# Hashed n-gram embedding, capped attention and a routed top-2 expert layer

A Trainium2 kernel in raw Bass, and a series of changes to it. Each change is traced through the code, then its result is given.

The kernel gathers hashed n-gram embeddings, projects them, applies an attention layer with capped scores, and routes every token to two of 32 experts. The expert phase walks 96 tiles of 128 rows as a software pipeline through `steps`, which unrolls a prologue, runs a hardware loop and unrolls an epilogue. In step j the tensor engine runs the gate matmuls of tile j into `bank[u % 2]`, the second matmul of tile j-2 into `bank[6 + w]` and the transpose of tile j+2, while the scalar engine stages `wr` for tile j+2 and computes Silu of tile j into `sg`. The vector engine writes `hhT` for tile j-1, copies `yy` for tile j-3, then copies `xgT` and writes `pair_i` for tile j+1; the sync engine loads `xg` and the gpsimd engine scatters `yy`. Counting semaphores order the engines; the Trainium skill ("PSUM — Partial Sum Buffer") states that an increment attached to an engine instruction fires on completion and that the vector queue is strict FIFO, so the count of a later vector instruction covers the earlier ones.

## The inputs

The reference program's inputs, by name, type and shape:

~~~text
x: int32 [16, 256]
L0_tok_emb_2: float32 [25000, 128]
L0_tok_emb_3: float32 [25000, 128]
L0_tok_emb_4: float32 [25000, 128]
L0_tok_proj_w: float32 [128, 384]
L0_tok_proj_b: float32 [128]
L0_attn_Wqkv: float32 [384, 128]
L0_attn_gamma: float32 [384]
L0_attn_beta: float32 [384]
L0_attn_Wproj: float32 [128, 128]
L0_attn_bproj: float32 [128]
L0_ffn_Wgate: float32 [128, 32]
L0_ffn_bgate: float32 [32]
L0_ffn_Wg: float32 [32, 128, 256]
L0_ffn_bg: float32 [32, 256]
L0_ffn_Wu: float32 [32, 128, 256]
L0_ffn_bu: float32 [32, 256]
L0_ffn_Wd: float32 [32, 256, 128]
L0_ffn_bd: float32 [32, 128]
~~~

## The kernel

This version passes the check below. Parts that the changes do not touch are left out, as marked.

~~~python
from contextlib import ExitStack
import concourse.bass as bass
from concourse import mybir
F32 = mybir.dt.float32
BF16 = mybir.dt.bfloat16
I16 = mybir.dt.int16
I32 = mybir.dt.int32
U32 = mybir.dt.uint32
ALU = mybir.AluOpType
ACT = mybir.ActivationFunctionType
AX = mybir.AxisListType.X
P = 128
B, S = 16, 256
NTOK = B * S
TPB = S // P
NT = NTOK // P
C = 128
NG = 3
VOCAB = 64
HASHED = 25000
HALO = 2
EPS = 1e-5
CAP = 4.0
HALF_UP = 2.0 ** -22
NE = 32
TOPK = 2
EPR = NE // B
FF = 256
FC = FF // P
REGION = NTOK + P
ROW = C + 4
NPAIR = TOPK * NTOK
NTILE = 96
NO_PAIR = 2.0 ** 30
ROUNDS = 4
RR = 4
BIG = 1.5 * 2.0 ** 23
FG = 4
NFG = NT // FG
FILL = (1, 2, 8, 10)
KEEP = (2, 1)
def live(b, n=B):
    return not isinstance(b, int) or 0 <= b < n
def last_gather(s):
    return isinstance(s, int) and s == B - 1
def upto(b, n=B):
    return min(b, n) if isinstance(b, int) else b
def after(eng, sem, count):
    if not isinstance(count, int) or count > 0:
        eng.wait_ge(sem, count)
def hold(eng, sem, count):
    if not isinstance(count, int) or count > 0:
        eng.wait_ge(sem, count)
        eng.nop(nofuse=True)
def steps(eng, first, steady, pairs, unroll, last, step):
    for b in range(first, steady):
        step(b, b % unroll)
    with eng.Fori(0, pairs) as i:
        for u in range(unroll):
            step(unroll * i + (steady + u), (steady + u) % unroll)
    for b in range(steady + pairs * unroll, last + 1):
        step(b, b % unroll)
def build(nc, x, emb, proj_w, proj_b, Wqkv, gamma, beta, Wproj, bproj, Wgate, bgate,
          Wg, bg, Wu, bu, Wd, bd, out):
    ctx = ExitStack()
    with ctx:
        def sb(name, shape, dt):
            return ctx.enter_context(nc.sbuf_tensor(name, shape, dt))
        sems = {}
        def sem(name):
            if name not in sems:
                sems[name] = ctx.enter_context(nc.semaphore(name))
            return sems[name]
        regions = nc.dram_tensor("regions", [NE * REGION, ROW], F32, kind="Internal").ap()
        results = nc.dram_tensor("results", [NPAIR, C], F32, kind="Internal").ap()
# ... lines 76 to 170 left out
        GU = 2 * FF + 2 * FC
        wgu_mem = sb("wgu_mem", [P, NE * GU], F32)
        wgu = wgu_mem[:, :].rearrange("p (e n) -> p e n", n=GU)
        wd = sb("wd", [P, NE, FC, C], F32)
        bias_f = sb("bias_f", [NE, 2 * FF + C], F32)
# ... lines 176 to 192 left out
        XR = 8
        YR = 4
        WR = 4
        pair_i = sb("pair_i", [P, XR, 1], U32)
        xg = grams_mem[:, 0:XR * ROW].rearrange("p (r c) -> p r c", r=XR)
        tile_e = grams_mem[:, XR * ROW:XR * ROW + P]
        yy = row_mem[:, 0:YR * C].rearrange("p (r c) -> p r c", r=YR)
        xgT = row_mem[:, YR * C:YR * C + 2 * P].rearrange("p (r c) -> p r c", r=2)
# ... lines 201 to 206 left out
        spare = NT * NE
        wr = late[:, spare:spare + WR * GU].rearrange("p (r n) -> p r n", r=WR)
        bias_r = late[0:NE, spare:spare + C]
        bias_m = att_mem[0:NE, 2 * (spare + C):2 * (spare + C) + C]
        bank = [ctx.enter_context(nc.psum_tensor(f"bank{i}", [P, 512], F32)) for i in range(8)]
        def rows_sent(b, w):
            return 16 * TPB * TOPK * (b - w) // RR if isinstance(b, int) else 16 * TPB * TOPK // RR * (b - w)
        block = ctx.enter_context(nc.Block())
        @block.sync
        def _(sp):
            xr = x.rearrange("b (t p) -> (b t) p", p=P)
            sp.wait_ge(sem("tok_clear"), 1)
            sp.dma_start(tok_i[:, HALO:HALO + P], xr).then_inc(sem("tok_in"), 16)
            sp.dma_start(tok_i[1:NT, 0:HALO], xr[0:NT - 1, P - HALO:P]).then_inc(sem("tok_in"), 16)
            sp.dma_start(tok_i[0:NT - 1, HALO + P:], xr[1:NT, 0:2]).then_inc(sem("tok_in"), 16)
            sp.dma_start(wemb[:, :], proj_w).then_inc(sem("wemb_in"), 16)
            sp.dma_start(projb_bc[:, :], proj_b.rearrange("(a n) -> a n", a=1).to_broadcast([P, C]))\
                .then_inc(sem("projb_in"), 16)
            sp.dma_start(wqkv[:, :, :], Wqkv.rearrange("(g p) c -> p g c", p=P)).then_inc(sem("wattn_in"), 16)
            sp.dma_start(wproj[:, :], Wproj).then_inc(sem("wattn_in"), 16)
            sp.dma_start(rows7[0:3, :], gamma.rearrange("(g p) -> g p", p=P)).then_inc(sem("wattn_in"), 16)
            sp.dma_start(rows7[3:6, :], beta.rearrange("(g p) -> g p", p=P)).then_inc(sem("wattn_in"), 16)
            sp.dma_start(rows7[6:7, :], bproj.rearrange("(a p) -> a p", a=1)).then_inc(sem("wattn_in"), 16)
            sp.dma_start(wgate[:, :], Wgate).then_inc(sem("wgate_in"), 16)
            sp.dma_start(bgate_bc[:, :], bgate.rearrange("(a n) -> a n", a=1).to_broadcast([P, NE]))\
                .then_inc(sem("wgate_in"), 16)
            sp.dma_start(bias_f[:, 0:FF], bg).then_inc(sem("bias_in"), 16)
            sp.dma_start(bias_f[:, FF:2 * FF], bu).then_inc(sem("bias_in"), 16)
            sp.dma_start(bias_f[:, 2 * FF:], bd).then_inc(sem("bias_in"), 16)
            with sp.Fori(0, B) as b:
                sp.wait_ge(sem("grams_used"), b + 1)
                e = b * EPR
                sp.dma_start(wgu[:, bass.ds(e, EPR), 0:FF], Wg[bass.ds(e, EPR)].rearrange("e h i -> h e i"))\
                    .then_inc(sem("experts_in"), 16)
                sp.dma_start(wgu[:, bass.ds(e, EPR), FF:2 * FF], Wu[bass.ds(e, EPR)].rearrange("e h i -> h e i"))\
                    .then_inc(sem("experts_in"), 16)
                sp.dma_start(wd[:, bass.ds(e, EPR)], Wd[bass.ds(e, EPR)].rearrange("e (c p) h -> p e c h", p=P))\
                    .then_inc(sem("experts_in"), 16)
            sp.wait_ge(sem("pad_made"), 1)
            sp.dma_start(regions.rearrange("(e r) c -> r e c", e=NE)[0:P],
                         pad_row[:, :].rearrange("p (a c) -> p a c", a=1).to_broadcast([P, NE, ROW]))\
                .then_inc(sem("pads_in"), 16)
            sp.wait_ge(sem("map_made"), 1)
            for w in range(RR):
                sp.wait_ge(sem(f"rows_sent{w}"), 16 * TPB * TOPK * B // RR)
            def load_tile(j, u):
                start = sp.value_load(tmap[0:1, bass.ds(P + j, 1)], min_val=0, max_val=NE * REGION - P)
                after(sp, sem("x_turned"), j - XR + 1)
                after(sp, sem("pair_kept"), j - XR + 1)
                sp.dma_start(xg[:, u, :], regions[bass.ds(start, P), :]).then_inc(sem(f"x_in{u}"), 16)
            steps(sp, 0, 8, 11, XR, NTILE - 1, load_tile)
            for u in range(XR):
                sp.wait_ge(sem(f"y_sent{u}"), 16 * NTILE // XR)
            res = results.rearrange("(t p k) c -> p t k c", k=TOPK, p=P)
            for g in range(NFG):
                sp.dma_start(y_fin[:, g], res[:, g * FG:(g + 1) * FG]).then_inc(sem(f"fin_in{g}"), 16)
        @block.gpsimd
        def _(pool):
            pool.memset(tok_i[:, :], 0).then_inc(sem("tok_clear"), 1)
            pool.memset(ident[:, :], 0.0).then_inc(sem("pool_c"), 1)
            pool.memset(before[:, :], 0.0).then_inc(sem("pool_c"), 1)
            pool.memset(pad_row[:, :], 0.0).then_inc(sem("pool_c"), 1)
            pool.wait_ge(sem("pool_c"), 3)
            pool.affine_select(out=ident[:, :], in_=ident[:, :], compare_op=ALU.not_equal, fill=1.0,
                               base=0, pattern=[[-1, P]], channel_multiplier=1).then_inc(sem("ident_made"), 1)
            pool.affine_select(out=before[:, :], in_=before[:, :], compare_op=ALU.is_ge, fill=1.0,
                               base=0, pattern=[[-1, P]], channel_multiplier=1).then_inc(sem("before_made"), 1)
            pool.memset(pad_row[:, C:C + 1], NO_PAIR).then_inc(sem("pad_made"), 1)
            pool.iota(part_i[:, :], pattern=[[0, 1]], base=0, channel_multiplier=1).then_inc(sem("iotas"), 1)
            pool.iota(number[:, :], pattern=[[TOPK * P, NT]], base=0, channel_multiplier=TOPK,
                      allow_small_or_imprecise_dtypes=True).then_inc(sem("iotas"), 1)
            pool.iota(iota_e[:, :], pattern=[[1, NE]], base=0, channel_multiplier=0,
                      allow_small_or_imprecise_dtypes=True).then_inc(sem("iotas"), 1)
            pool.iota(region0[:, :], pattern=[[REGION, NE]], base=P, channel_multiplier=0,
                      allow_small_or_imprecise_dtypes=True).then_inc(sem("iotas"), 1)
            pool.wait_ge(sem("ids_made"), 1)
            def gather(b, u):
                hold(pool, sem(f"grams_in{u}"), 16 * TPB * NG * ((b - u) // 2) if isinstance(b, int)
                      else 8 * TPB * NG * (b - u))
                pool.tensor_copy(id_ring[:, u, :].rearrange("p (t n) -> p t n", n=NG),
                                 ids[:, bass.ds(b * TPB, TPB), :]).then_inc(sem("ids_staged"), 1)
                hold(pool, sem("ids_staged"), b + 1)
                hold(pool, sem("grams_used"), b - 1)
                for t in range(TPB):
                    for n in range(NG):
                        k = t * NG + n
                        pool.indirect_dma_start(grams[:, u, t, n, :], None, emb[n],
                                                bass.IndirectOffsetOnAxis(ap=id_ring[:, u, k:k + 1], axis=0))\
                            .then_inc(sem(f"grams_in{u}"), 16)
            steps(pool, 0, 2, 7, 2, B - 1, gather)
            pool.wait_ge(sem("pads_in"), 16)
            def dispatch(s, u):
                b, w = s - 3, (u - 3) % RR
                if live(b):
                    hold(pool, sem(f"rows_sent{w}"), rows_sent(b, w))
                    pool.tensor_copy(row[:, w, :, C:C + 1],
                                     number[:, bass.ds(b * TPB, TPB)].rearrange("p (t a) -> p t a", a=1))\
                        .then_inc(sem("numbered"), 1)
                b, v = s, u % 2
# ... lines 306 to 314 left out
                if live(b):
                    hold(pool, sem("top_made"), b + 1)
                    pool.tensor_copy(lg_all[:, bass.ds(b * TPB, TPB), :], lg[:, :, :]).then_inc(sem("lg_kept"), 1)
                b, w = s - 5, (u - 5) % RR
                if live(b):
                    hold(pool, sem("numbered"), b + 1)
                    hold(pool, sem("slot_made"), b + 1)
                    for i in range(TPB * TOPK):
                        pool.indirect_dma_start(
                            regions, bass.IndirectOffsetOnAxis(ap=slot[:, w, i:i + 1], axis=0),
                            row[:, w, i // TOPK, :], None).then_inc(sem(f"rows_sent{w}"), 16)
            steps(pool, 0, 5, 2, 4, B + 4, dispatch)
            def collect(j, u):
                hold(pool, sem("y_made"), j + 1)
                pool.indirect_dma_start(
                    results, bass.IndirectOffsetOnAxis(ap=pair_i[:, u, :], axis=0), yy[:, u % YR, :], None,
                    bounds_check=NPAIR - 1, oob_is_err=False).then_inc(sem(f"y_sent{u}"), 16)
            steps(pool, 0, 4, 11, XR, NTILE - 1, collect)
        @block.tensor
        def _(pe):
# ... lines 335 to 356 left out
            def turn(s, u):
                b, v = s, u
                if live(b):
                    pe.wait_ge(sem(f"grams_in{v}"), 8 * TPB * NG * (b - v) + 16 * TPB * NG)
                    after(pe, sem("gramsT_a"), b - 1)
                    after(pe, sem("gramsT_b"), b - 1)
                    for n in range(NG):
                        for t in range(TPB):
                            dst = bank[2 * v + n // 2][:, (n % 2) * S + t * P:(n % 2) * S + (t + 1) * P]
                            last = pe.transpose(dst, grams[:, v, t, n, :], ident[:, :])
                    last.then_inc(sem("grams_used"), 1)
            def embed(s, u):
                if not last_gather(s):
                    turn(s, u)
                b, v = s - 1, 1 - u
# ... lines 372 to 381 left out
                if live(b):
# ... lines 383 to 386 left out
                    for t in range(TPB):
                        last = pe.matmul(bank[7][:, 0:C + 1], xs[:, v, t, 0:C], xs[:, v, t, :],
                                         start=(isinstance(b, int) and b == 0 and t == 0),
                                         stop=(isinstance(b, int) and b == B - 1 and t == TPB - 1))
                    last.then_inc(sem("xs_turned"), 1)
                if last_gather(s):
                    turn(s, u)
            steps(pe, 0, 4, 5, 2, B + 1, embed)
            def keep_clock(n, to=5):
                for _ in range(n):
                    pe.matmul(bank[to][:, :], onesb[:, :], xsT[:, 0:512], start=True, stop=True)
# ... lines 398 to 417 left out
            def scores(b, v, q):
                c, i = q // 2, q % 2
                if q == 0:
                    pe.wait_ge(sem("qk_made"), b + 1)
                for half in range(2):
                    after(pe, sem(f"att_made{half}"), 4 * b + (q - 1))
                    g = half * (P // 2)
                    for par in range(2):
                        last = pe.matmul(bank[2 * half + i][:, par * S:(par + 1) * S],
                                         kT[g:g + P // 2, v, c * P:(c + 1) * P], qh[g:g + P // 2, v, 2 * i + par, :],
                                         start=True, stop=True)
                    last.then_inc(sem(f"scored{half}"), 1)
            def attend(s, u):
# ... lines 431 to 474 left out
                if live(b):
                    after(pe, sem("qk_read"), b)
                    for g in range(2):
                        for part in range(3):
                            last = pe.matmul(bank[4][:, g * S:(g + 1) * S], qkT3[:, part, g * C:(g + 1) * C],
                                             xsT[:, bass.ds(b * S, S)], start=(part == 0), stop=(part == 2))
                    last.then_inc(sem("qk_out"), 1)
                if live(s):
# ... lines 483 to 494 left out
                b, w = s - 3, (u - 3) % RR
                if live(b):
                    pe.wait_ge(sem("row_made"), b + 1)
                    after(pe, sem("logits_made"), b)
                    after(pe, sem("slot_read"), b - 1)
                    for t in range(TPB):
                        last = pe.transpose(bank[7][:, t * P:(t + 1) * P], row[:, w, t, 0:C], ident[:, :])
                    last.then_inc(sem("x2_turned"), 1)
                if live(s):
                    scores(s, u % 2, 3)
                b = s + 1
                if live(b):
                    after(pe, sem("v_read"), b)
                    after(pe, sem("h2_made"), b - 2)
                    for t in range(TPB):
                        for part in range(3):
                            pe.matmul(bank[5][:, t * C:(t + 1) * C], xsT[:, bass.ds(b * S + t * P, P)],
                                      vT3[:, part, :], start=(part == 0), stop=False)
                        last = pe.matmul(bank[5][:, t * C:(t + 1) * C], onesb[0:3, :], bv3[:, :], start=False, stop=True)
                    last.then_inc(sem("v_out"), 1)
            steps(pe, -1, 5, 2, 4, B + 4, attend)
            pe.wait_ge(sem("total_made"), 1)
            pe.matmul(bank[0][:, 0:NE], onesb[:, :], total[:, :], start=True, stop=True).then_inc(sem("counted"), 1)
            pe.wait_ge(sem("map_cols"), 1)
            for i in range(2):
                pe.matmul(bank[1][0:1, i * P:(i + 1) * P], mapf[:, i:i + 1], ident[:, :], start=True, stop=True)
            pe.matmul(bank[1][:, 2 * P:3 * P], mapf[:, 0:1].to_broadcast([P, P]), ident[:, :], start=True, stop=True)\
                .then_inc(sem("map_turned"), 1)
            pe.wait_ge(sem("map_made"), 1)
            pe.wait_ge(sem("bias3_made"), 1)
            pe.wait_ge(sem("experts_in"), 16 * 3 * B)
            pe.wait_ge(sem("slot_read"), B)
            def expert_tile(j, u):
                if live(j, NTILE):
                    pe.wait_ge(sem("xgT_made"), j + 1)
                    pe.wait_ge(sem("weights_staged"), j + 1)
                    after(pe, sem("hh_made"), j - 1)
                    for c in range(2 * FC):
                        last = pe.matmul(bank[u % 2][:, c * P:(c + 1) * P], wr[:, u % WR, c * P:(c + 1) * P],
                                         xgT[:, u % 2, :], start=True, stop=True)
                    last.then_inc(sem("gu_out"), 1)
                i = j - 2
                if live(i, NTILE):
                    w = u % 2
                    e = pe.value_load(tmap[0:1, bass.ds(i, 1)], min_val=0, max_val=NE - 1)
                    pe.wait_ge(sem("hh_made"), i + 1)
                    after(pe, sem("y_made"), i - 1)
                    yb = bank[6 + w]
                    pe.matmul(yb[:, 0:C], sel3[:, bass.ds(e, 1)].to_broadcast([3 * NE, P]),
                              bias3[:, :], start=True, stop=False)
                    for c in range(FC):
                        last = pe.matmul(yb[:, 0:C], hhT[:, w, c * P:(c + 1) * P],
                                         wd[:, bass.ds(e, 1), c, :].rearrange("p a n -> p (a n)"),
                                         start=False, stop=(c == FC - 1))
                    last.then_inc(sem("y_out"), 1)
                i = j + 2
                if live(i, NTILE):
                    w = (u + 2) % XR
                    pe.wait_ge(sem(f"x_in{w}"), 16 * (i // XR + 1) if isinstance(i, int) else 2 * (i - w) + 16)
                    after(pe, sem("xgT_made"), i - 1)
                    pe.transpose(bank[2 + w % 2][:, 0:P], xg[:, w, 0:C], ident[:, :]).then_inc(sem("x_turned"), 1)
            steps(pe, -2, 3, 11, XR, NTILE + 1, expert_tile)
        @block.scalar
        def _(act):
            act.wait_ge(sem("cols_made"), 1)
            def turn(s, u):
                b, v = s, u
                if live(b):
                    act.wait_ge(sem("grams_used"), b + 1)
                    after(act, sem("projected"), b - 1)
                    act.activation(gramsT[:, v, 2, 2:S - 1], bank[2 * v + 1][:, 2:S - 1], ACT.Copy)\
                        .then_inc(sem("gramsT_b"), 1)
            def embed(s, u):
                if not last_gather(s):
                    turn(s, u)
                b, v = s - 1, 1 - u
                if live(b):
                    act.wait_ge(sem("stats_made"), b + 1)
                    act.activation(sd[:, v, :], mv[:, v, :, 1], ACT.Sqrt, bias=eps[:, :]).then_inc(sem("sd_made"), 1)
                    act.wait_ge(sem("nmr_made"), b + 1)
                    after(act, sem("xs_made"), b - 1)
                    for t in range(TPB):
                        last = act.activation(xi[:, v, t, :],
                                              h_all[:, bass.ds(b * TPB + t, 1), :].rearrange("p a c -> p (a c)"),
                                              ACT.Relu, scale=rstd[:, v, t:t + 1], bias=nmr[:, v, t:t + 1])
                    last.then_inc(sem("xi_made"), 1)
                b = s - 2
                if live(b):
                    act.wait_ge(sem("xs_turned"), b + 1)
                    act.activation(xsT[:, bass.ds(b * S, S)], bank[6][:, 0:S // 2].bitcast(BF16), ACT.Copy)\
                        .then_inc(sem("xsT_made"), 1)
                if last_gather(s):
                    turn(s, u)
            steps(act, 0, 4, 5, 2, B + 1, embed)
            act.wait_ge(sem("bn_var"), 1)
            act.activation(bn_sd[:, :], muvar[:, 1, :], ACT.Sqrt, bias=eps[:, :]).then_inc(sem("bn_sd"), 1)
            act.wait_ge(sem("bn_made"), 1)
            def att_upper(b, v, q):
                act.wait_ge(sem("scored1"), 4 * b + (q + 1))
                if q == 0:
                    after(act, sem("attended"), b - 1)
                act.activation(att[:, v, 2 * (q // 2) + 1, q % 2].rearrange("p a n -> p (a n)"), bank[2 + q % 2][:, :],
                               ACT.Relu, scale=-1.0, bias=four[:, :]).then_inc(sem("att_made1"), 1)
            def attend(s, u):
# ... lines 599 to 612 left out
                if live(b):
                    act.wait_ge(sem("nmr2_made"), b + 1)
                    after(act, sem(f"rows_sent{w}"), rows_sent(b, w))
                    for t in range(TPB):
                        last = act.activation(row[:, w, t, 0:C],
                                              h_all[:, bass.ds(b * TPB + t, 1), :].rearrange("p a c -> p (a c)"),
                                              ACT.Identity, scale=rstd[:, v, t:t + 1], bias=nmr[:, v, t:t + 1])
                    last.then_inc(sem("row_made"), 1)
                b, v = s + 1, (u + 1) % 2
                if live(b):
                    act.wait_ge(sem("qk_out"), b + 1)
                    after(act, sem("qk_made"), b - 1)
                    act.activation(qi[:, v, :], bank[4][:, 0:S], ACT.Relu, scale=bn_a[:, 0:1], bias=bn_bh[:, 0:1])
                    act.activation(ki[:, v, :], bank[4][:, S:2 * S], ACT.Relu, scale=bn_a[:, 1:2], bias=bn_bh[:, 1:2])\
                        .then_inc(sem("qk_read"), 1)
                if live(s):
                    att_upper(s, u % 2, 2)
                if live(s):
                    att_upper(s, u % 2, 3)
                b = s - 3
                if live(b):
                    act.wait_ge(sem("x2_turned"), b + 1)
                    after(act, sem("routed"), b)
                    act.activation(x2T[:, :], bank[7][:, 0:S], ACT.Copy).then_inc(sem("x2T_made"), 1)
                b, v = s - 1, (u - 1) % 2
                if live(b):
                    act.wait_ge(sem("attended"), b + 1)
                    act.wait_ge(sem("o_bias_made"), b + 1)
                    after(act, sem("oT_made"), b - 1)
                    act.activation(oi[:, v, :], bank[6][:, 0:S], ACT.Identity, scale=o_scale[:, :], bias=o_bias[:, v:v + 1])\
                        .then_inc(sem("o_read"), 1)
            steps(act, -1, 5, 2, 4, B + 2, attend)
            act.wait_ge(sem("shifted"), 1)
            act.activation(e_all[:, :, :], e_all[:, :, :], ACT.Exp)
            act.activation(e2[:, :], e2[:, :], ACT.Exp).then_inc(sem("exps_made"), 1)
            act.wait_ge(sem("map_made"), 1)
            act.wait_ge(sem("experts_in"), 16 * 3 * B)
            act.wait_ge(sem("biases_made"), 1)
            def expert_tile(j, u):
                if live(j + 2, NTILE):
                    e = act.value_load(tmap[0:1, bass.ds(j + 2, 1)], min_val=0, max_val=NE - 1)
                i = j + 2
                if live(i, NTILE):
                    after(act, sem("hh_made"), i - WR + 1)
                    act.activation(wr[:, (u + 2) % WR, :], wgu[:, bass.ds(e, 1), :].rearrange("p a n -> p (a n)"),
                                   ACT.Copy).then_inc(sem("weights_staged"), 1)
                if live(j, NTILE):
                    act.wait_ge(sem("gu_out"), j + 1)
                    after(act, sem("hh_made"), j - 1)
                    for c in range(FC):
                        last = act.activation(sg[:, u % 2, c * P:(c + 1) * P], bank[u % 2][:, c * P:(c + 1) * P],
                                              ACT.Silu, bias=wr[:, u % WR, 2 * FF + c:2 * FF + c + 1])
                    last.then_inc(sem("silu_made"), 1)
            steps(act, -2, 4, 11, XR, NTILE - 1, expert_tile)
            o = out.rearrange("b (t p) c -> p (b t) c", p=P)
            for g in range(NFG):
                act.wait_ge(sem("fin_made"), g + 1)
                act.dma_start(o[:, g * FG:(g + 1) * FG, :], h_all[:, g * FG:(g + 1) * FG, :]).then_inc(sem("out_written"), 16)
            act.wait_ge(sem("out_written"), 16 * NFG)
        @block.vector
        def _(dve):
            chained = [0]
            def chain(ins):
                chained[0] += 1
                ins.then_inc(sem("dve_chain"), 1)
                dve.wait_ge(sem("dve_chain"), chained[0])
            dve.memset(onesb[:, :], 1.0)
            dve.memset(onesf[:, :], 1.0)
            dve.memset(eps[:, :], EPS)
            dve.memset(four[:, :], CAP)
            dve.memset(gramsT[:, :, :, :], 0.0)
            dve.memset(xs[:, :, :, :], 1.0)
            dve.memset(veo[:, :, :, :, :], 0.0)
            dve.memset(row[:, :, :, :], 0.0)
            dve.memset(seen[:, :, :, :], 0.0)
            chain(dve.memset(picks[:, :, :, :], 0.0))
            dve.wait_ge(sem("tok_in"), 48)
            chain(dve.tensor_copy(tok_f[:, :], tok_i[:, :]))
            def push(dst, h, j):
                n = dst.shape[-1]
                t, q = h_t[:, 0:n], h_q[:, 0, 0:n]
                token = tok_f[:, HALO + P + j - n:HALO + P + j]
                chain(dve.scalar_tensor_tensor(out=t, in0=h, scalar=float(VOCAB), in1=token, op0=ALU.mult, op1=ALU.add))
                chain(dve.tensor_scalar(q, t, 1.0 / HASHED, BIG, ALU.mult, ALU.add))
                chain(dve.tensor_scalar(q, q, -BIG, -float(HASHED), ALU.add, ALU.mult))
                chain(dve.tensor_tensor(dst, t, q, ALU.add))
            push(hsh[:, 0, :], tok_f[:, HALO - 2:HALO - 2 + P + 1], 0)
            push(hsh[:, 1, :], hsh[:, 0, :], 1)
            push(hsh[:, 2, 1:], hsh[:, 1, 0:P], 1)
            chain(dve.tensor_scalar(h_q[:, :, 1:], hsh[:, :, 1:], 0.0, float(HASHED), ALU.is_lt, ALU.mult))
# ... lines 703 to 720 left out
            def split(part0, part1, part2, w, r1, r2):
                chain(dve.tensor_copy(part0, w))
                chain(dve.tensor_tensor(r1, w, part0, ALU.subtract))
                chain(dve.tensor_copy(part1, r1))
                chain(dve.tensor_tensor(r2, r1, part1, ALU.subtract))
                chain(dve.tensor_copy(part2, r2))
# ... lines 727 to 738 left out
            dve.wait_ge(sem("bias_turned"), 1)
            dve.tensor_copy(wgu[:, :, 2 * FF:].rearrange("p e c -> p c e"),
                            bank[4][:, P:P + 2 * FC * NE].rearrange("p (c e) -> p c e", e=NE)).then_inc(sem("biases_made"), 1)
            dve.sem_inc(sem("setup_done"), 1)
# ... lines 743 to 754 left out
            def turn(s, u):
                b, v = s, u
                if live(b):
                    dve.wait_ge(sem("grams_used"), b + 1)
                    after(dve, sem("projected"), b - 1)
                    dve.tensor_copy(gramsT[:, v, 0, 1:S], bank[2 * v][:, 1:S])
                    dve.tensor_copy(gramsT[:, v, 1, 1:S - 1], bank[2 * v][:, S + 1:2 * S - 1]).then_inc(sem("gramsT_a"), 1)
            def embed(s, u):
                b, v = s - 2, u
                if live(b):
                    dve.wait_ge(sem("xi_made"), b + 1)
                    after(dve, sem("xs_turned"), b - 1)
                    dve.tensor_scalar(xs[:, v, :, 0:C], xi[:, v], CAP, None, ALU.min).then_inc(sem("xs_made"), 1)
                if not last_gather(s):
                    turn(s, u)
                b, v = s - 1, 1 - u
                if live(b):
                    dve.wait_ge(sem("projected"), b + 1)
                    hb = h_all[:, bass.ds(b * TPB, TPB), :]
                    dve.tensor_tensor(hb, bank[4 + v][:, 0:S].rearrange("p (t c) -> p t c", c=C),
                                      projb_bc[:, :].rearrange("p (a c) -> p a c", a=1).to_broadcast([P, TPB, C]),
                                      ALU.add).then_inc(sem("h_made"), 1)
                    hold(dve, sem("h_made"), b + 1)
                    for t in range(TPB):
                        last = dve.bn_stats(st[:, v, t, :], h_all[:, bass.ds(b * TPB + t, 1), :].rearrange("p a c -> p (a c)"))
                    last.then_inc(sem("halves_made"), 1)
                    hold(dve, sem("halves_made"), b + 1)
# ... lines 782 to 817 left out
            def att_lower(b, v, q):
                dve.wait_ge(sem("scored0"), 4 * b + (q + 1))
                if q == 0:
                    after(dve, sem("attended"), b - 1)
                dve.tensor_scalar(att[:, v, 2 * (q // 2), q % 2].rearrange("p a n -> p (a n)"), bank[q % 2][:, :],
                                  CAP, None, ALU.min).then_inc(sem("att_made0"), 1)
            def attend(s, u):
# ... lines 825 to 883 left out
                if live(b):
                    dve.wait_ge(sem("proj_out"), b + 1)
                    hb = h_all[:, bass.ds(b * TPB, TPB), :]
                    dve.tensor_tensor(hb, bank[5][:, 0:S].rearrange("p (t c) -> p t c", c=C), hb, ALU.add)\
                        .then_inc(sem("h2_made"), 1)
# ... lines 889 to 903 left out
                if live(b):
                    hold(dve, sem("h2_made"), b + 1)
                    for t in range(TPB):
                        last = dve.bn_stats(st[:, v, t, :], h_all[:, bass.ds(b * TPB + t, 1), :].rearrange("p a c -> p (a c)"))
                    last.then_inc(sem("halves2_made"), 1)
                b, v = s - 4, (u - 4) % 2
# ... lines 910 to 951 left out
                                           op0=ALU.add, op1=ALU.add))
            chain(dve.tensor_scalar(passed[:, :], upto_t[:, :], part_f[:, 0:1], None, ALU.is_le))
            chain(dve.tensor_reduce(mapc[:, 0:1], passed[:, :], AX, ALU.add))
            chain(dve.tensor_scalar(owner[:, :], iota_e[:, :], mapc[:, 0:1], None, ALU.is_equal))
            chain(dve.tensor_tensor(owner[:, :], owner[:, :], origin[:, :], ALU.mult))
            chain(dve.tensor_reduce(mapc[:, 1:2], owner[:, :], AX, ALU.add))
            chain(dve.scalar_tensor_tensor(out=mapf[:, 1:2], in0=part_f[:, :], scalar=-float(P), in1=mapc[:, 1:2],
                                           op0=ALU.mult, op1=ALU.add))
            chain(dve.tensor_scalar(mapf[:, 1:2], mapf[:, 1:2], 0.0, None, ALU.max))
            chain(dve.tensor_scalar(mapf[:, 0:1], mapc[:, 0:1], float(NE - 1), None, ALU.min))
            dve.sem_inc(sem("map_cols"), 1)
            dve.wait_ge(sem("map_turned"), 1)
            dve.tensor_copy(tmap[:, :], bank[1][0:1, 0:2 * P]).then_inc(sem("map_made"), 1)
            chain(dve.tensor_copy(tile_e, bank[1][:, 2 * P:3 * P]))
            def sent(i, u):
                return 16 * (i // XR + 1) if isinstance(i, int) else 2 * (i - u) + 16
            def expert_tile(j, u):
                if isinstance(j, int) and j == 1:
                    dve.wait_ge(sem("exps_made"), 1)
                    chain(dve.tensor_reduce(den[:, :], e_all[:, :, :], AX, ALU.add))
                    chain(dve.reciprocal(w12[:, 0, :], den[:, :]))
                    chain(dve.tensor_tensor(w12[:, 1, :], w12[:, 0, :], e2[:, :], ALU.mult))
                i = j - 1
                if live(i, NTILE):
                    w = (u - 1) % 2
                    dve.wait_ge(sem("silu_made"), i + 1)
                    after(dve, sem("y_out"), i - 1)
                    for c in range(FC):
                        last = dve.scalar_tensor_tensor(out=hhT[:, w, c * P:(c + 1) * P],
                                                        in0=bank[w][:, FF + c * P:FF + (c + 1) * P],
                                                        scalar=wr[:, (u - 1) % WR, 2 * FF + FC + c:2 * FF + FC + c + 1],
                                                        in1=sg[:, w, c * P:(c + 1) * P], op0=ALU.add, op1=ALU.mult)
                    last.then_inc(sem("hh_made"), 1)
                i = j - 3
                if live(i, NTILE):
                    w = (u - 3) % YR
                    dve.wait_ge(sem("y_out"), i + 1)
                    q = (u - 3 - YR) % XR
                    after(dve, sem(f"y_sent{q}"), sent(i - YR, q))
                    dve.tensor_copy(yy[:, w, :], bank[6 + w % 2][:, 0:C]).then_inc(sem("y_made"), 1)
                i = j + 1
                if live(i, NTILE):
                    w = (u + 1) % XR
                    dve.wait_ge(sem("x_turned"), i + 1)
                    after(dve, sem("gu_out"), i - 1)
                    dve.tensor_copy(xgT[:, w % 2, :], bank[2 + w % 2][:, 0:P]).then_inc(sem("xgT_made"), 1)
                    after(dve, sem(f"y_sent{w}"), sent(i - XR, w))
                    dve.scalar_tensor_tensor(out=pair_i[:, w, :], in0=xg[:, w, C + 1:C + 2], scalar=tile_e[:, bass.ds(i, 1)],
                                             in1=xg[:, w, C:C + 1], op0=ALU.not_equal, op1=ALU.add)\
                        .then_inc(sem("pair_kept"), 1)
            steps(dve, -1, 5, 11, XR, NTILE + 2, expert_tile)
            for g in range(NFG):
                dve.wait_ge(sem(f"fin_in{g}"), 16)
                for k in range(TOPK):
                    for t in range(FG):
                        tt = g * FG + t
                        last = dve.scalar_tensor_tensor(out=h_all[:, tt, :], in0=y_fin[:, g, t, k, :],
                                                        scalar=w12[:, k, tt:tt + 1], in1=h_all[:, tt, :],
                                                        op0=ALU.mult, op1=ALU.add)
                    last.then_inc(sem("fin_part"), 1)
                    dve.wait_ge(sem("fin_part"), TOPK * g + k + 1)
                dve.sem_inc(sem("fin_made"), 1)
_INS = ['x', 'L0_tok_emb_2', 'L0_tok_emb_3', 'L0_tok_emb_4', 'L0_tok_proj_w', 'L0_tok_proj_b', 'L0_attn_Wqkv',
        'L0_attn_gamma', 'L0_attn_beta', 'L0_attn_Wproj', 'L0_attn_bproj', 'L0_ffn_Wgate', 'L0_ffn_bgate',
        'L0_ffn_Wg', 'L0_ffn_bg', 'L0_ffn_Wu', 'L0_ffn_bu', 'L0_ffn_Wd', 'L0_ffn_bd']
def kernel(**inputs):
    import numpy as _np
    import concourse.bacc as _bacc
    from concourse import mybir as _mybir
    from concourse.bass_utils import run_bass_kernel_spmd as _run
    nc = _bacc.Bacc("TRN2", target_bir_lowering=False, num_devices=1)
    arrays, aps = {}, {}
    for name in _INS:
        a = _np.ascontiguousarray(inputs[name])
        arrays[f"in_{name}"] = a
        aps[name] = nc.dram_tensor(f"in_{name}", a.shape, _mybir.dt.from_np(a.dtype), kind="ExternalInput").ap()
    out = nc.dram_tensor("out_h", (B, S, C), F32, kind="ExternalOutput").ap()
    a = [aps[n] for n in _INS]
    build(nc, a[0], a[1:4], *a[4:], out)
    r = _run(nc, [arrays], core_ids=[0])
    return r.results[0]["out_h"]
~~~

## The check

Each version is built for the chip and then run in the instruction-level simulator with its race detector on. The run must end, and the outputs must be finite and agree with the reference within bounds. A version can fail by a data race (a PSUM bank conflict among them), a semaphore race, a deadlock, NaN or inf, wrong values, a read of memory that it has not written, or a refusal by the build. The simulator fills memory that was never written with NaN and refuses most reads of bytes that still belong to an earlier tile.

## Change 1, to the kernel above

~~~diff
--- before.py
+++ after.py
@@ -251,7 +251,6 @@
                 sp.wait_ge(sem(f"rows_sent{w}"), 16 * TPB * TOPK * B // RR)
             def load_tile(j, u):
                 start = sp.value_load(tmap[0:1, bass.ds(P + j, 1)], min_val=0, max_val=NE * REGION - P)
-                after(sp, sem("x_turned"), j - XR + 1)
                 after(sp, sem("pair_kept"), j - XR + 1)
                 sp.dma_start(xg[:, u, :], regions[bass.ds(start, P), :]).then_inc(sem(f"x_in{u}"), 16)
             steps(sp, 0, 8, 11, XR, NTILE - 1, load_tile)
@@ -528,7 +527,6 @@
                 if live(j, NTILE):
                     pe.wait_ge(sem("xgT_made"), j + 1)
                     pe.wait_ge(sem("weights_staged"), j + 1)
-                    after(pe, sem("hh_made"), j - 1)
                     for c in range(2 * FC):
                         last = pe.matmul(bank[u % 2][:, c * P:(c + 1) * P], wr[:, u % WR, c * P:(c + 1) * P],
                                          xgT[:, u % 2, :], start=True, stop=True)
@@ -551,7 +549,6 @@
                 if live(i, NTILE):
                     w = (u + 2) % XR
                     pe.wait_ge(sem(f"x_in{w}"), 16 * (i // XR + 1) if isinstance(i, int) else 2 * (i - w) + 16)
-                    after(pe, sem("xgT_made"), i - 1)
                     pe.transpose(bank[2 + w % 2][:, 0:P], xg[:, w, 0:C], ident[:, :]).then_inc(sem("x_turned"), 1)
             steps(pe, -2, 3, 11, XR, NTILE + 1, expert_tile)
         @block.scalar
@@ -651,18 +648,18 @@
             def expert_tile(j, u):
                 if live(j + 2, NTILE):
                     e = act.value_load(tmap[0:1, bass.ds(j + 2, 1)], min_val=0, max_val=NE - 1)
-                i = j + 2
-                if live(i, NTILE):
-                    after(act, sem("hh_made"), i - WR + 1)
-                    act.activation(wr[:, (u + 2) % WR, :], wgu[:, bass.ds(e, 1), :].rearrange("p a n -> p (a n)"),
-                                   ACT.Copy).then_inc(sem("weights_staged"), 1)
                 if live(j, NTILE):
                     act.wait_ge(sem("gu_out"), j + 1)
-                    after(act, sem("hh_made"), j - 1)
                     for c in range(FC):
                         last = act.activation(sg[:, u % 2, c * P:(c + 1) * P], bank[u % 2][:, c * P:(c + 1) * P],
                                               ACT.Silu, bias=wr[:, u % WR, 2 * FF + c:2 * FF + c + 1])
                     last.then_inc(sem("silu_made"), 1)
+                i = j + 2
+                if live(i, NTILE):
+                    if not live(j, NTILE) or isinstance(j, int):
+                        after(act, sem("hh_made"), i - WR + 1)
+                    act.activation(wr[:, (u + 2) % WR, :], wgu[:, bass.ds(e, 1), :].rearrange("p a n -> p (a n)"),
+                                   ACT.Copy).then_inc(sem("weights_staged"), 1)
             steps(act, -2, 4, 11, XR, NTILE - 1, expert_tile)
             o = out.rearrange("b (t p) c -> p (b t) c", p=P)
             for g in range(NFG):
@@ -985,7 +982,8 @@
                 i = j - 3
                 if live(i, NTILE):
                     w = (u - 3) % YR
-                    dve.wait_ge(sem("y_out"), i + 1)
+                    if not live(j - 1, NTILE):
+                        dve.wait_ge(sem("y_out"), i + 1)
                     q = (u - 3 - YR) % XR
                     after(dve, sem(f"y_sent{q}"), sent(i - YR, q))
                     dve.tensor_copy(yy[:, w, :], bank[6 + w % 2][:, 0:C]).then_inc(sem("y_made"), 1)
@@ -993,9 +991,7 @@
                 if live(i, NTILE):
                     w = (u + 1) % XR
                     dve.wait_ge(sem("x_turned"), i + 1)
-                    after(dve, sem("gu_out"), i - 1)
                     dve.tensor_copy(xgT[:, w % 2, :], bank[2 + w % 2][:, 0:P]).then_inc(sem("xgT_made"), 1)
-                    after(dve, sem(f"y_sent{w}"), sent(i - XR, w))
                     dve.scalar_tensor_tensor(out=pair_i[:, w, :], in0=xg[:, w, C + 1:C + 2], scalar=tile_e[:, bass.ds(i, 1)],
                                              in1=xg[:, w, C:C + 1], op0=ALU.not_equal, op1=ALU.add)\
                         .then_inc(sem("pair_kept"), 1)
~~~

The change drops several semaphore waits in the expert loop's sync, tensor and vector parts, restricts others to certain steps, and moves the scalar `wr` copy after the Silu. Two things are to be checked: whether `hh_made` for tile j-2 is reached before gate matmuls, Silu and the copy reuse `bank[u % 2]`, `sg` and `wr`, and whether `y_sent` precedes each `pair_i` overwrite.

In vector step j-1 the queue holds the `hhT` write of tile j-2, then the `xgT` copy of tile j. That write waits for `silu_made` at j-1, so Silu of tile j-2 has finished with `bank[u % 2]`. The gate matmuls keep `pe.wait_ge(sem("xgT_made"), j + 1)`, which in a strict FIFO queue covers the `hhT` write. Silu inherits this through `act.wait_ge(sem("gu_out"), j + 1)`. The loop's `wr` copy, now behind Silu, inherits it for the slot that tile j-2 held (`WR = 4`). All three reuses are ordered.

`pair_i` has 8 slots, so tile j+1 replaces tile j-7. Earlier in that vector step the `yy` copy waits with `q = (u - 3 - YR) % XR`, equal to (u+1) % 8, for `sent(i - YR, q)`, where i - YR is j-7. That is the removed semaphore and count.

The other removed waits repeat kept ones. `silu_made` at j implies `gu_out` at j, `pair_kept` follows `x_turned`, the gates' wait frees `bank[2 + w % 2]`, and the `hhT` write already waits for `y_out` at j-2.

Verdict: it passes the check.

Result: the version passed the check.

## Change 2, to the kernel above

~~~diff
--- before.py
+++ after.py
@@ -251,7 +251,6 @@
                 sp.wait_ge(sem(f"rows_sent{w}"), 16 * TPB * TOPK * B // RR)
             def load_tile(j, u):
                 start = sp.value_load(tmap[0:1, bass.ds(P + j, 1)], min_val=0, max_val=NE * REGION - P)
-                after(sp, sem("x_turned"), j - XR + 1)
                 after(sp, sem("pair_kept"), j - XR + 1)
                 sp.dma_start(xg[:, u, :], regions[bass.ds(start, P), :]).then_inc(sem(f"x_in{u}"), 16)
             steps(sp, 0, 8, 11, XR, NTILE - 1, load_tile)
@@ -537,8 +536,9 @@
                 if live(i, NTILE):
                     w = u % 2
                     e = pe.value_load(tmap[0:1, bass.ds(i, 1)], min_val=0, max_val=NE - 1)
-                    pe.wait_ge(sem("hh_made"), i + 1)
-                    after(pe, sem("y_made"), i - 1)
+                    if isinstance(j, int) and not live(j, NTILE):
+                        pe.wait_ge(sem("hh_made"), i + 1)
+                        pe.wait_ge(sem("y_made"), i - 1)
                     yb = bank[6 + w]
                     pe.matmul(yb[:, 0:C], sel3[:, bass.ds(e, 1)].to_broadcast([3 * NE, P]),
                               bias3[:, :], start=True, stop=False)
@@ -551,7 +551,6 @@
                 if live(i, NTILE):
                     w = (u + 2) % XR
                     pe.wait_ge(sem(f"x_in{w}"), 16 * (i // XR + 1) if isinstance(i, int) else 2 * (i - w) + 16)
-                    after(pe, sem("xgT_made"), i - 1)
                     pe.transpose(bank[2 + w % 2][:, 0:P], xg[:, w, 0:C], ident[:, :]).then_inc(sem("x_turned"), 1)
             steps(pe, -2, 3, 11, XR, NTILE + 1, expert_tile)
         @block.scalar
@@ -651,18 +650,18 @@
             def expert_tile(j, u):
                 if live(j + 2, NTILE):
                     e = act.value_load(tmap[0:1, bass.ds(j + 2, 1)], min_val=0, max_val=NE - 1)
-                i = j + 2
-                if live(i, NTILE):
-                    after(act, sem("hh_made"), i - WR + 1)
-                    act.activation(wr[:, (u + 2) % WR, :], wgu[:, bass.ds(e, 1), :].rearrange("p a n -> p (a n)"),
-                                   ACT.Copy).then_inc(sem("weights_staged"), 1)
                 if live(j, NTILE):
                     act.wait_ge(sem("gu_out"), j + 1)
-                    after(act, sem("hh_made"), j - 1)
                     for c in range(FC):
                         last = act.activation(sg[:, u % 2, c * P:(c + 1) * P], bank[u % 2][:, c * P:(c + 1) * P],
                                               ACT.Silu, bias=wr[:, u % WR, 2 * FF + c:2 * FF + c + 1])
                     last.then_inc(sem("silu_made"), 1)
+                i = j + 2
+                if live(i, NTILE):
+                    if not live(j, NTILE) or isinstance(j, int):
+                        after(act, sem("hh_made"), i - WR + 1)
+                    act.activation(wr[:, (u + 2) % WR, :], wgu[:, bass.ds(e, 1), :].rearrange("p a n -> p (a n)"),
+                                   ACT.Copy).then_inc(sem("weights_staged"), 1)
             steps(act, -2, 4, 11, XR, NTILE - 1, expert_tile)
             o = out.rearrange("b (t p) c -> p (b t) c", p=P)
             for g in range(NFG):
~~~

The change drops the load's `x_turned`, the transpose's `xgT_made` and Silu's `hh_made` waits, limits the second matmul's `hh_made` and `y_made` waits to steps past the last tile, and moves the scalar `wr` copy after the Silu. Two things are to be checked: whether `bank[6 + w]` has been copied to `yy` before each matmul overwrites it, and whether every reader of a `wr` slot finishes before its refill.

Tile j-2 writes the bank that tile j-4 used, and the `yy` copy of tile j-4 sits in vector step j-1, ahead of the `xgT` copy of tile j. With a live gate tile, the tensor engine first passes `pe.wait_ge(sem("xgT_made"), j + 1)`, and the strict FIFO vector queue makes that count include the `yy` copy. The gates' kept wait for `hh_made` at j-1 is the i + 1 that the second matmul drops in these steps, so `hhT` is written too. Steps 96 and 97 have no gate tile. There i is 94 and 95, and `pe.wait_ge(sem("y_made"), i - 1)` asks for 93 and 94, the copies of tiles 92 and 93, which held banks 6 and 7. Every overwrite follows its copy.

A `wr` slot serves tile j-2, then tile j+2. Its readers are the gates, Silu and the `hhT` write of tile j-2. The loop's copy follows `act.wait_ge(sem("gu_out"), j + 1)`, and the gates of tile j waited for `hh_made` at j-1. That is the `hhT` write's count, and that write waited for `silu_made`. Integer steps keep their own `hh_made` wait. The same `gu_out` chain replaces Silu's dropped `hh_made` wait, so `sg` of tile j-2 has been read.

`pair_kept` likewise implies `x_turned`, and the gates' `xgT_made` wait frees `bank[2 + w % 2]` before the transpose.

Verdict: it passes the check.

Result: the version passed the check.

## Change 3, on top of change 1

~~~diff
--- before.py
+++ after.py
@@ -535,8 +535,8 @@
                 if live(i, NTILE):
                     w = u % 2
                     e = pe.value_load(tmap[0:1, bass.ds(i, 1)], min_val=0, max_val=NE - 1)
-                    pe.wait_ge(sem("hh_made"), i + 1)
-                    after(pe, sem("y_made"), i - 1)
+                    if isinstance(j, int) and not live(j, NTILE):
+                        pe.wait_ge(sem("hh_made"), i + 1)
                     yb = bank[6 + w]
                     pe.matmul(yb[:, 0:C], sel3[:, bass.ds(e, 1)].to_broadcast([3 * NE, P]),
                               bias3[:, :], start=True, stop=False)
~~~

The change drops the `y_made` wait before the second expert matmul and keeps its `hh_made` wait only in steps past the last tile. Two things are to be checked: whether `hhT` is complete before the matmul reads it in steps with a live gate tile, and whether `bank[6 + w]` has been copied to `yy` before the matmul overwrites it in steps past `NTILE`.

In a step with a live gate tile, the second matmul of tile j-2 stands behind `pe.wait_ge(sem("xgT_made"), j + 1)`. Vector step j-1 writes `hhT` for tile j-2 and copies `yy` for tile j-4 before it copies `xgT` for tile j. The queue is strict FIFO, so in these steps `hhT` is complete and the bank is free.

`NTILE` is 96, so step 96 passes no `xgT_made` wait. There i is 94 and w is 0, and the matmul overwrites `bank[6]`, which holds tile 92. Its only wait is `hh_made` at 95, raised by the first work of vector step 95. The `yy` copy of tile 92 comes after that write in the same step and first waits on `y_sent0`. The last `xgT_made` count came from vector step 94, whose `yy` copy was tile 91.

Nothing orders the tensor write after the vector read of `bank[6]`. The Trainium skill ("PSUM — Partial Sum Buffer") gives a hardware error and wrong data for that overlap. Step 97 has the same gap on `bank[7]`, one step later.

Verdict: it fails with a data race.

Result: the version failed with a data race.

~~~text
PsumBankConflict: PSUM bank conflict (core 0): PE WRITE(bank6) and the earlier DVE READ(bank6) both use PSUM bank 6, partitions 0-31, and nothing orders them: the earlier instruction is DVE instruction #1244 and engine PE is only synchronized with DVE instructions through #1243. Two engines may not access one 2048-byte PSUM bank within the same 32-partition quadrant at the same time, reads included and whether or not their bytes overlap (here partitions 0-127 on DVE and 0-127 on PE): the bank is one single-ported RAM per partition and the hardware does not arbitrate. On trn2 the NEFF runs to completion and NRT reports TRAINIUM_NC_ERROR_TYPE_PSUM_COLLISION (NRT_EXEC_COMPLETED_WITH_ERR, code 1004), a colliding read can return corrupted data and a colliding Activation or DVE write is mostly dropped; measured for every pairing of a PE write, an Activation read or write and a DVE read or write in one block, clean across quadrants and across banks. Order the two with a semaphore wait, or put them on different banks. (neuron-cc's scheduler fences such pairs, in a pass concourse does not run; Tile serializes the accesses to each PSUM bank.)
[cut]
~~~

## Change 4, on top of change 2

~~~diff
--- before.py
+++ after.py
@@ -527,7 +527,6 @@
                 if live(j, NTILE):
                     pe.wait_ge(sem("xgT_made"), j + 1)
                     pe.wait_ge(sem("weights_staged"), j + 1)
-                    after(pe, sem("hh_made"), j - 1)
                     for c in range(2 * FC):
                         last = pe.matmul(bank[u % 2][:, c * P:(c + 1) * P], wr[:, u % WR, c * P:(c + 1) * P],
                                          xgT[:, u % 2, :], start=True, stop=True)
@@ -992,9 +991,7 @@
                 if live(i, NTILE):
                     w = (u + 1) % XR
                     dve.wait_ge(sem("x_turned"), i + 1)
-                    after(dve, sem("gu_out"), i - 1)
                     dve.tensor_copy(xgT[:, w % 2, :], bank[2 + w % 2][:, 0:P]).then_inc(sem("xgT_made"), 1)
-                    after(dve, sem(f"y_sent{w}"), sent(i - XR, w))
                     dve.scalar_tensor_tensor(out=pair_i[:, w, :], in0=xg[:, w, C + 1:C + 2], scalar=tile_e[:, bass.ds(i, 1)],
                                              in1=xg[:, w, C:C + 1], op0=ALU.not_equal, op1=ALU.add)\
                         .then_inc(sem("pair_kept"), 1)
~~~

The change removes the gate matmuls' `hh_made` wait and the vector engine's `gu_out` and `y_sent` waits around the `xgT` copy. Two things are to be checked: whether `xgT_made` at j + 1 guarantees that `hhT` for tile j-2 is written before the second matmul reads it, and whether each `pair_i` slot's scatter has completed before `pair_kept` work rewrites it.

Vector step j-1 writes `hhT` for tile j-2 and raises `hh_made` to j-1, copies `yy` for tile j-4, then copies `xgT` for tile j and raises `xgT_made` to j+1. The queue is strict FIFO, so the last count includes the first two. The tensor engine waits for it before the gates, and the second matmul of tile j-2 follows them in that step. The first such matmul is at step 2, on count 3, after vector step 1 wrote tile 0. Steps 96 and 97 have no gates and wait for `hh_made` at 95 and 96 themselves. Each `hhT` is written before it is read. The same count puts the gates' overwrite of `bank[u % 2]` and, through `gu_out`, Silu's write of `sg` and the loop's `wr` copy after that `hhT` write.

Tile j+1 replaces tile j-7 in `pair_i`. The `yy` copy earlier in the step waits on `y_sent` with q = (u-7) % 8, the same slot, for `sent(i - YR, q)`, where i - YR is j-7. The slot's next scatter needs `y_made` at j+2, raised in vector step j+4, so the count means tile j-7 has landed.

The `xgT` copy replaces tile j-1, and `silu_made` at j, already waited for, implies `gu_out` at j.

Verdict: it passes the check.

Result: the version passed the check.

## Change 5, on top of change 2

~~~diff
--- before.py
+++ after.py
@@ -527,7 +527,6 @@
                 if live(j, NTILE):
                     pe.wait_ge(sem("xgT_made"), j + 1)
                     pe.wait_ge(sem("weights_staged"), j + 1)
-                    after(pe, sem("hh_made"), j - 1)
                     for c in range(2 * FC):
                         last = pe.matmul(bank[u % 2][:, c * P:(c + 1) * P], wr[:, u % WR, c * P:(c + 1) * P],
                                          xgT[:, u % 2, :], start=True, stop=True)
@@ -984,7 +983,8 @@
                 i = j - 3
                 if live(i, NTILE):
                     w = (u - 3) % YR
-                    dve.wait_ge(sem("y_out"), i + 1)
+                    if not live(j - 1, NTILE):
+                        dve.wait_ge(sem("y_out"), i + 1)
                     q = (u - 3 - YR) % XR
                     after(dve, sem(f"y_sent{q}"), sent(i - YR, q))
                     dve.tensor_copy(yy[:, w, :], bank[6 + w % 2][:, 0:C]).then_inc(sem("y_made"), 1)
~~~

The change removes the gate matmuls' `hh_made` wait and makes the `y_out` wait before the `yy` copy apply only when tile j-1 is not live. Two things are to be checked: whether the `y_out` wait preceding the `hhT` write covers the tile that `yy` copies, and whether `xgT_made` orders the `hhT` writes before the second matmul's reads.

The `hhT` write of step j has i = j-1 and runs `after(dve, sem("y_out"), i - 1)`, a wait for j-2. The `yy` copy later in that step has i = j-3, and its own wait is for i + 1, again j-2. The first `yy` copy is at step 3, where the count is 1, so `after` does emit the wait. Tile j-1 is live through step 96. In steps 97 and 98 the `hhT` write is absent, and the new condition emits `dve.wait_ge(sem("y_out"), i + 1)` with 95 and 96. Each copied tile has been produced.

Vector step j-1 writes `hhT` for tile j-2, after `silu_made` at j-1, and then copies `xgT` for tile j. The tensor engine waits for `xgT_made` at j+1 ahead of the gates, and the strict FIFO queue makes that count include the `hhT` write. The gates' reuse of `bank[u % 2]`, the second matmul's read of `hhT` and, through `gu_out`, the reuse of `sg` and of the `wr` slot come after it. Steps 96 and 97 wait for `hh_made` at 95 and 96 directly, so the last two tiles are ordered too.

Verdict: it passes the check.

Result: the version passed the check.
